# A change to a kernel

A Trainium2 kernel in Tile. Each change is traced through the code before it is run; then its result is given, and at the end why.

## The inputs

From the reference program:

~~~python
kernel_name = 'mk_pixart_resid_d2_seqx_r8_7837e1'
~~~

The reference program's inputs, by name, type and shape:

~~~text
x: float32 [16, 128, 128]
cond_1024: float32 [16, 128]
ctx_1024: float32 [16, 77, 128]
L0_xcond_attn1_wq: float32 [128, 1024]
L0_xcond_attn1_wk: float32 [128, 1024]
L0_xcond_attn1_wv: float32 [128, 1024]
L0_xcond_attn1_wo: float32 [1024, 128]
L0_xcond_attn1_bo: float32 [128]
L0_xcond_attn2_wq: float32 [128, 1024]
L0_xcond_attn2_wk: float32 [128, 1024]
L0_xcond_attn2_wv: float32 [128, 1024]
L0_xcond_attn2_wo: float32 [1024, 128]
L0_xcond_attn2_bo: float32 [128]
L0_xcond_ff_w1: float32 [128, 1024]
L0_xcond_ff_b1: float32 [1024]
L0_xcond_ff_w2: float32 [512, 128]
L0_xcond_ff_b2: float32 [128]
L0_xcond_norm1_w: float32 [128, 256]
L0_xcond_norm1_b: float32 [256]
L0_xcond_norm2_w: float32 [128, 256]
L0_xcond_norm2_b: float32 [256]
L0_xcond_norm3_w: float32 [128, 256]
L0_xcond_norm3_b: float32 [256]
L0_ffn_sg: float32 [352, 128]
L0_ffn_su: float32 [352, 128]
L0_ffn_sd: float32 [128, 352]
L0_ffn_rg: float32 [7, 352, 128]
L0_ffn_ru: float32 [7, 352, 128]
L0_ffn_rd: float32 [7, 128, 352]
L0_ffn_wr: float32 [7, 128]
L0_ffn_rb: float32 [7]
L1_xcond_q_mu: float32 [1, 1, 128]
L1_xcond_q_logsig: float32 [1, 1, 128]
L1_xcond_lnkv_g: float32 [128]
L1_xcond_lnkv_b: float32 [128]
L1_xcond_lnq_g: float32 [128]
L1_xcond_lnq_b: float32 [128]
L1_xcond_lnm_g: float32 [128]
L1_xcond_lnm_b: float32 [128]
L1_xcond_lnp_g: float32 [128]
L1_xcond_lnp_b: float32 [128]
L1_xcond_wk: float32 [128, 128]
L1_xcond_bk: float32 [128]
L1_xcond_wv: float32 [128, 128]
L1_xcond_bv: float32 [128]
L1_xcond_wq: float32 [128, 128]
L1_xcond_bq: float32 [128]
L1_xcond_wu: float32 [128, 128]
L1_xcond_bu: float32 [128]
L1_xcond_w1: float32 [128, 128]
L1_xcond_b1: float32 [128]
L1_xcond_w2: float32 [128, 128]
L1_xcond_b2: float32 [128]
L1_ffn_w_gate: float32 [128, 8]
L1_ffn_b_gate: float32 [8]
L1_ffn_W1: float32 [8, 128, 512]
L1_ffn_b1: float32 [8, 512]
L1_ffn_W2: float32 [8, 512, 128]
L1_ffn_b2: float32 [8, 128]
~~~

## The kernel

This version passes the check below. Parts that the changes do not touch are left out, as marked.

~~~python
import math
from contextlib import ExitStack
import concourse.bass as bass
import concourse.tile as tile
from concourse import mybir
from concourse._compat import with_exitstack
from concourse.ap import dram_disjoint_views
from concourse.masks import make_identity
F32 = mybir.dt.float32
I32 = mybir.dt.int32
AF = mybir.ActivationFunctionType
ALU = mybir.AluOpType
AX = mybir.AxisListType
PSUM = bass.MemoryType.PSUM
P = 128
B = 16
D = 128
NC = 77
H = 16
DH = 64
EX0 = 8
I0 = 352
EX1 = 8
M1 = 512
T_SLOTS = 3
LN_EPS = 1e-5
PARTS = ((0, 12), (12, 4))
WBUFS = 6
WT = 1156
IP = 384
def n_tiles(pairs, ne):
    return (pairs + ne * (P - 1)) // P
C_NORM = 0
C_FFB1 = 6
C_LNKV, C_LNQ, C_LNM = 14, 16, 18
C_BK, C_BV, C_BQ, C_B1S = 20, 21, 22, 23
N_COLS = 24
(R_BO1, R_BO2, R_FFB2, R_QMU, R_QLS, R_LNPG, R_LNPB, R_BU, R_B2S) = range(9)
R_COND = 9
R_SMALL = 25
N_ROWS = 25 * 128 + 23
@with_exitstack
def pixart_kernel(
    ctx: ExitStack,
    tc: tile.TileContext,
    x: bass.AP,
    ctx_tok: bass.AP,
    ctx_feat: bass.AP,
    cond_t: bass.AP,
    cols: bass.AP,
    rows: bass.AP,
    norm_w: bass.AP,
    attn_w: bass.AP,
    glu_w: bass.AP,
    moe0_w: bass.AP,
    slot_w: bass.AP,
    moe1_w: bass.AP,
    gate_w: bass.AP,
    out: bass.AP,
):
    nc = tc.nc
    V, S, G, PE = nc.vector, nc.scalar, nc.gpsimd, nc.tensor
    const = ctx.enter_context(tc.tile_pool(name="const", bufs=1))
    sm = ctx.enter_context(tc.tile_pool(name="sm", bufs=6))
    zp = ctx.enter_context(tc.tile_pool(name="zp", bufs=2))
    att_ctx = ExitStack()
    psS = att_ctx.enter_context(tc.tile_pool(name="psS", bufs=2, space=PSUM))
    psT = att_ctx.enter_context(tc.tile_pool(name="psT", bufs=2, space=PSUM))
    psM = att_ctx.enter_context(tc.tile_pool(name="psM", bufs=2, space=PSUM))
    x0 = const.tile([P, B, D], F32, name="x0")
    r = const.tile([P, B, D], F32, name="r")
    cols_sb = const.tile([P, N_COLS], F32, name="cols_sb")
    condT = const.tile([P, B], F32, name="condT")
    attc = att_ctx.enter_context(tc.tile_pool(name="attc", bufs=1))
    normw = attc.tile([P, 6, D], F32, name="normw")
    ctxT = attc.tile([P, B * NC], F32, name="ctxT")
    brow = const.tile([P, 9, D], F32, name="brow")
    srow = const.tile([P, 23], F32, name="srow")
    gluw = const.tile([P, 12, D], F32, name="gluw")
    slotw = const.tile([P, 6, D], F32, name="slotw")
    gatew = const.tile([P, 15], F32, name="gatew")
    wsh = const.tile([P, 3 * IP], F32, name="wsh")
    xr = x.rearrange("b s d -> s b d")
    dma = nc.sync.dma_start
    wpool = att_ctx.enter_context(tc.tile_pool(name="w", bufs=4))
    def load_w(src, n, name):
        t = wpool.tile([P, n], F32, name=name, tag="w")
        dma(out=t, in_=src)
        return t
    dma(out=x0[:, 0:2, :], in_=xr[:, 0:2, :])
    dma(out=cols_sb, in_=cols)
    dma(out=condT, in_=cond_t)
    dma(out=normw, in_=norm_w.rearrange("p (k d) -> p k d", d=D))
    w_att = [load_w(attn_w[0], 2048, "wa0"), load_w(attn_w[1], 2048, "wa1")]
    dma(out=brow, in_=rows[0, 0 : 9 * D].partition_broadcast(P).rearrange("p (k d) -> p k d", d=D))
    dma(out=srow, in_=rows[0, R_SMALL * D : N_ROWS].partition_broadcast(P))
    for b in range(2, B, 2):
        dma(out=x0[:, b : b + 2, :], in_=xr[:, b : b + 2, :])
    dma(out=ctxT, in_=ctx_feat)
    w_att += [load_w(attn_w[2], 2048, "wa2"), load_w(attn_w[3], 2048, "wa3")]
    dma(out=gluw, in_=glu_w.rearrange("p (k d) -> p k d", d=D))
    dma(out=gatew, in_=gate_w)
    dma(out=wsh, in_=moe0_w[0:P, :])
    dma(out=slotw, in_=slot_w.rearrange("p (k d) -> p k d", d=D))
    dram = ctx.enter_context(tc.tile_pool(name="dram", bufs=1, space=bass.MemoryType.DRAM))
    zero_sb = zp.tile([P, 4, D], F32, name="zero_sb", tag="z")
    G.memset(zero_sb, 0.0)
    def scratch(nm, nt):
        z = dram.tile([nt * P, D], F32, name=f"sorted_z{nm}")
        y = dram.tile([nt * P, D], F32, name=f"sorted_y{nm}")
        for j in range(0, nt, 4):
            n = min(4, nt - j)
            dma(out=z[j * P : (j + n) * P, :].rearrange("(k p) d -> p k d", p=P), in_=zero_sb[:, :n, :])
        return z, y
    ident = const.tile([P, P], F32, name="ident")
    make_identity(nc, ident)
    def col(i, p=P):
        return cols_sb[:p, i : i + 1]
    ada_sc = const.tile([P, 3, B], F32, name="ada_sc")
    ada_sh = const.tile([P, 3, B], F32, name="ada_sh")
    for k in range(3):
        pe = psM.tile([P, 2, B], F32, name=f"ada{k}", tag="mm")
        for j in range(2):
            PE.matmul(pe[:, j, :], lhsT=normw[:, 2 * k + j, :], rhs=condT, start=True, stop=True)
        V.tensor_scalar(ada_sc[:, k, :], pe[:, 0, :], col(C_NORM + 2 * k), 1.0, ALU.add, ALU.add)
        V.tensor_scalar(ada_sh[:, k, :], pe[:, 1, :], col(C_NORM + 2 * k + 1), None, ALU.add)
    mhalf = const.tile([P, 4], F32, name="mhalf")
    G.memset(mhalf, -0.5)
    def small(nm, tag, p, n, lane):
        return sm.tile([P, 4], F32, name=f"{tag}{nm}", tag=f"{tag}{lane}", bufs=6 if lane == "" else 2)[:p, :n]
    def rsqrt(v, p, n, nm, lane):
        y = small(nm, "y", p, n, lane)
        G.tensor_tensor(y, v, mhalf[:p, :n], ALU.pow)
        return y
    def ln_stats(src, p, n, nm, lane="", mean_of="scaled"):
        st = sm.tile([P, 4, 6], F32, name=f"st{nm}", tag=f"st{lane}", bufs=6 if lane == "" else 2)[:p, :n, :]
        for i in range(n):
            V.bn_stats(st[:, i, :], src[:, i, :])
        me, qe, mo, qo = (st[:, :, k] for k in (1, 2, 4, 5))
        dm, mean, q = (small(nm, k, p, n, lane) for k in ("dm", "mv", "qq"))
        if lane != "" and mean_of:
            G.tensor_tensor(mean, me, mo, ALU.add)
            G.tensor_scalar(mean, mean, -0.5 if mean_of == "scaled" else 0.5, None, ALU.mult)
        V.tensor_tensor(dm, me, mo, ALU.subtract)
        V.scalar_tensor_tensor(q, qe, D * LN_EPS, qo, ALU.add, ALU.add)
        V.scalar_tensor_tensor(dm, dm, 0.25, dm, ALU.mult, ALU.mult)
        V.scalar_tensor_tensor(q, q, 1.0 / D, dm, ALU.mult, ALU.add)
        rs = rsqrt(q, p, n, nm, lane)
        if lane != "":
            if mean_of == "scaled":
                G.tensor_tensor(mean, mean, rs, ALU.mult)
            return rs, mean
        V.tensor_tensor(mean, me, mo, ALU.add)
        V.tensor_scalar(mean, mean, 0.5, None, ALU.mult)
        return rs, mean
    def normalize(dst, src, rs, mean, n):
        for i in range(n):
            V.tensor_scalar(
                dst[:, i, :], src[:, i, :], mean[:, i : i + 1], rs[:, i : i + 1], ALU.subtract, ALU.mult
            )
    def scale_shift(dst, src, rs, nmr, n):
        for i in range(n):
            V.tensor_scalar(dst[:, i, :], src[:, i, :], rs[:, i : i + 1], nmr[:, i : i + 1], ALU.mult, ALU.add)
    def t_tag(g):
        return "t"
    def scale_on(dst, src, rs, n, k):
        for i in range(k):
            V.tensor_scalar(dst[:, i, :], src[:, i, :], rs[:, i : i + 1], None, ALU.mult)
        for i in range(k, n):
            S.activation(dst[:, i, :], src[:, i, :], AF.Copy, scale=rs[:, i : i + 1])
    def transpose_n(z, p, n, nm, g=0):
        t = psT.tile([P, 4, P], F32, name=f"t{nm}", tag=t_tag(g))
        for i in range(n):
            PE.transpose(t[:, i, :p], z[:, i, :], ident[:p, :p])
        return t
    def row_add(ap, k, n):
        G.tensor_tensor(ap, ap, brow[:, k, :].unsqueeze(1).to_broadcast([P, n, D]), ALU.add)
    GB = 2
    GT = GB * P
    def attn_prologue(g, ap_):
        ph, gi = divmod(g, B // GB)
        b0 = gi * GB
        rg = r[:, b0 : b0 + GB, :]
        z = zp.tile([P, 4, D], F32, name=f"za{g}", tag="z")
# ... lines 185 to 192 left out
        hT = zp.tile([P, 512], F32, name=f"ha{g}", tag="h")
# ... lines 194 to 200 left out
        nk = P if ph == 0 else NC
        kvT = hT if ph == 0 else ctxT[:, b0 * NC : (b0 + GB) * NC]
        wqk, wvo = w_att[2 * ph], w_att[2 * ph + 1]
        qT = ap_.tile([P, 8, GT], F32, name=f"q{g}", tag="q")
        kT = ap_.tile([P, 8, GT], F32, name=f"k{g}", tag="k")
        v = ap_.tile([P, GB, H, DH], F32, name=f"v{g}", tag="v")
        for dst, src, w0, n in ((qT, hT, 0, GT), (kT, kvT, 1024, GB * nk)):
            for c in range(0, 8, 2):
                pq = psM.tile([P, 2, 256], F32, name=f"pq{g}_{w0}_{c}", tag="mm")
# ... lines 210 to 213 left out
        for i in range(GB):
            for hh in range(2):
                pv = psM.tile([P, 8, DH], F32, name=f"pv{g}_{i}_{hh}", tag="mm")
# ... lines 217 to 221 left out
        return dict(ph=ph, b0=b0, nk=nk, qT=qT, kT=kT, v=v, wo=wvo, g=g)
    def scores(st, i, hg, ap_):
        nk, nm = st["nk"], f"{st['g']}_{i}_{hg}"
        ps = psS.tile([P, 2, 512], F32, name=f"s{nm}", tag="s")
# ... lines 226 to 235 left out
        mx = sm.tile([P, 2, 4], F32, name=f"mx{nm}", tag="mx")
        V.tensor_reduce(mx, pv, AX.X, ALU.max)
        e = ap_.tile([P, 2, 4, P], F32, name=f"e{nm}", tag="e", bufs=4)[:, :, :, :nk]
        V.tensor_tensor(e, pv, mx.unsqueeze(3).to_broadcast([P, 2, 4, nk]), ALU.subtract)
        S.activation(e, e, AF.Exp, scale=1.0 / math.sqrt(DH))
        ri = sm.tile([P, 2, 4], F32, name=f"ri{nm}", tag="ri")
# ... lines 242 to 245 left out
    def attend_t(st, i, hg, e, ap_):
        nk, nm = st["nk"], f"{st['g']}_{i}_{hg}"
        eT = ap_.tile([P, 2, 4, P], F32, name=f"eT{nm}", tag="eT", bufs=3)
        for par in range(2):
            t = psT.tile([P, 4, P], F32, name=f"te{nm}_{par}", tag="t")
            for j in range(4):
                PE.transpose(t[:nk, j, :], e[:, par, j, :], ident)
            (S.copy if par == 0 else V.tensor_copy)(eT[:nk, par], t[:nk])
        return eT
    def attend_v(st, i, hg, eT, oT):
        nk, nm = st["nk"], f"{st['g']}_{i}_{hg}"
        po = psM.tile([P, 4, P], F32, name=f"po{nm}", tag="mm")
        for j in range(4):
            for par in range(2):
                PE.matmul(
                    po[par * DH : (par + 1) * DH, j, :], lhsT=st["v"][:nk, i, 8 * hg + 2 * j + par, :],
                    rhs=eT[:nk, par, j, :], start=True, stop=True,
                )
        (S.copy if hg == 0 else V.tensor_copy)(oT[:, 4 * hg : 4 * hg + 4, :], po)
    def attn_project(st, i, oT):
        b = st["b0"] + i
        y = psM.tile([P, D], F32, name=f"ya{st['g']}_{i}", tag="mm")
        for c in range(8):
            PE.matmul(
                y, lhsT=oT[:, c, :], rhs=st["wo"][:, 1024 + c * D : 1024 + (c + 1) * D],
                start=(c == 0), stop=(c == 7),
            )
        V.tensor_tensor(r[:, b, :], y, r[:, b, :], ALU.add)
    def norm_t(g, nm):
        rg = r[:, 4 * g : 4 * g + 4, :]
        rs, mean = ln_stats(rg, P, 4, nm)
        z = zp.tile([P, 4, D], F32, name=f"z{nm}", tag="z")
        normalize(z, rg, rs, mean, 4)
        return transpose_n(z, P, 4, nm, g)
    def glu_prologue(g):
        t = norm_t(g, f"gl{g}")
        hT = zp.tile([P, 512], F32, name=f"hg{g}", tag="h")
# ... lines 283 to 288 left out
        rg = r[:, 4 * g : 4 * g + 4, :]
# ... lines 290 to 292 left out
    def token_major(y, lhs, rhs, n):
        for t in range(4):
            for c in range(n):
                PE.matmul(
                    y[:, t, :], lhsT=lhs(c)[:, t * P : (t + 1) * P], rhs=rhs(c),
                    start=(c == 0), stop=(c == n - 1),
                )
    NG = 2 * B // GB
    ap_ = att_ctx.enter_context(tc.tile_pool(name="att", bufs=2))
    if True:
# ... lines 303 to 307 left out
        for n, (g, i) in enumerate(units):
# ... lines 309 to 317 left out
            oT = ap_.tile([P, 8, P], F32, name=f"oT{g}_{i}", tag="oT")
# ... lines 319 to 326 left out
    psS = ctx.enter_context(tc.tile_pool(name="psS2", bufs=3, space=PSUM))
    psX = ctx.enter_context(tc.tile_pool(name="psX", bufs=1, space=PSUM))
    psT = psM = ctx.enter_context(tc.tile_pool(name="psL", bufs=1, space=PSUM))
    def t_tag(g):
        return f"mm{g}"
    def wide(nm):
        return psS.tile([P, 512], F32, name=nm, tag="s")
    ph = ctx.enter_context(tc.tile_pool(name="ph", bufs=2))
    wt = ctx.enter_context(tc.tile_pool(name="wt", bufs=WBUFS))
    rt = ctx.enter_context(tc.tile_pool(name="rt", bufs=1))
    slp = ctx.enter_context(tc.tile_pool(name="slp", bufs=1))
    ctxn = slp.tile([NC, B, D], F32, name="ctxn")
    dma(out=ctxn, in_=ctx_tok.rearrange("b n d -> n b d"))
    cb = slp.tile([P, B, D], F32, name="cb")
# ... lines 341 to 344 left out
    def glu_body(g, hT):
        u = ph.tile([P, 4, 512], F32, name=f"u{g}", tag="act")
        for c in range(4):
            ps = {}
            for j in (1, 0):
                ps[j] = wide(f"glu{g}_{c}_{j}")
                PE.matmul(ps[j], lhsT=gluw[:, 4 * j + c, :], rhs=hT, start=True, stop=True)
            ge = ph.tile([P, 512], F32, name=f"ge{g}_{c}", tag="gate")
            S.activation(ge, ps[1], AF.Gelu, bias=col(C_FFB1 + 4 + c))
            V.scalar_tensor_tensor(u[:, c, :], ps[0], col(C_FFB1 + c), ge, ALU.add, ALU.mult)
        y = psX.tile([P, 4, D], F32, name=f"yg{g}", tag="x")
        token_major(y, lambda c: u[:, c, :], lambda c: gluw[:, 8 + c, :], 4)
        rg = r[:, 4 * g : 4 * g + 4, :]
        V.tensor_tensor(rg, y, rg, ALU.add)
    def one_hot_max(lg, ne, nm, oh, lane):
        m = small(nm, "m", P, 4, lane)
        V.tensor_reduce(m, lg, AX.X, ALU.max)
        V.tensor_tensor(oh, lg, m.unsqueeze(2).to_broadcast([P, 4, ne]), ALU.is_equal)
        desc = srow[:, 23 - ne : 23].unsqueeze(1).to_broadcast([P, 4, ne])
        V.tensor_tensor(oh, oh, desc, ALU.mult)
        f = small(nm, "f", P, 4, lane)
        V.tensor_reduce(f, oh, AX.X, ALU.max)
        V.tensor_tensor(oh, oh, f.unsqueeze(2).to_broadcast([P, 4, ne]), ALU.is_equal)
        return m
    def router(i, zT, w0, ne, bias0, nm):
        pl = psM.tile([P, 4, 8], F32, name=f"pl{nm}", tag=t_tag(i))
        for t in range(4):
            PE.matmul(pl[:, t, :ne], lhsT=zT[:, t * P : (t + 1) * P], rhs=gatew[:, w0 : w0 + ne], start=True, stop=True)
        lg = sm.tile([P, 4, 8], F32, name=f"lg{nm}", tag=f"lg{i}", bufs=1)[:, :, :ne]
        V.tensor_tensor(lg, pl[:, :, :ne], srow[:, bias0 : bias0 + ne].unsqueeze(1).to_broadcast([P, 4, ne]), ALU.add)
        return lg
    before = rt.tile([P, P], F32, name="before")
    G.memset(before, 1.0)
    G.affine_select(
        out=before, in_=before, compare_op=ALU.is_gt, fill=0.0, base=0, pattern=[[1, P]], channel_multiplier=-1
    )
    ones = rt.tile([P, P], F32, name="ones")
    G.memset(ones, 1.0)
    NTM = n_tiles(2 * PARTS[0][1] * P, EX0 - 1)
    tile0 = rt.tile([P, NTM], F32, name="tile0")
    G.iota(tile0, pattern=[[P, NTM]], base=0, channel_multiplier=0, allow_small_or_imprecise_dtypes=True)
    w_issue = []
    class Routed:
        def __init__(self, kind, part, ne, nk, w, w0):
            self.nm = nm = f"{kind}{part}_"
            self.part, self.ne, self.nk, self.w, self.w0 = part, ne, nk, w, w0
            self.chained = False
            self.then = None
            self.ws = []
            self.b0, self.nb = PARTS[part]
            nb = self.nb
            self.nt = n_tiles(nk * nb * P, ne)
            self.sz, self.sy = scratch(nm, self.nt)
            self.z = self.tile([P, nb, D], "z")
            self.oh = self.tile([P, nk, nb, ne], "oh")
            self.any = self.tile([P, nb + 1, ne], "any")
            self.cum = self.tile([P, nb + 1, ne], "cum")
            self.wk = self.tile([P, nk, nb], "wk")
            V.memset(self.any[:, nb, :], 0.0)
            V.memset(self.cum[:, 0, :], 0.0)
        def tile(self, shape, tag, dt=F32):
            return rt.tile(shape, dt, name=f"{tag}{self.nm}", tag=f"{tag}{self.part}")
        def group(self, i):
            return slice(4 * i, 4 * i + 4)
        def normed(self, i, nm):
            g = self.b0 // 4 + i
            rg = r[:, 4 * g : 4 * g + 4, :]
            rs, mean = ln_stats(rg, P, 4, nm, g)
            z = self.z[:, self.group(i), :]
            scale_shift(z, rg, rs, mean, 4)
            t = transpose_n(z, P, 4, nm, g)
            zT = rt.tile([P, 512], F32, name=f"zT{nm}", tag="zT", bufs=3)
            S.copy(zT, t.rearrange("p a b -> p (a b)"))
            return zT
        def count(self, i):
            for b in range(4 * i, 4 * i + 4):
                V.tensor_tensor(self.cum[:, b + 1, :], self.cum[:, b, :], self.any[:, b, :], ALU.add)
        def sort(self):
            nm, ne, nk, nt, nb = self.nm, self.ne, self.nk, self.nt, self.nb
            pr = psM.tile([P, nb + 1, ne], F32, name=f"rank{nm}", tag=t_tag(self.b0 // 4))
            PE.matmul(pr, lhsT=before, rhs=self.any, start=True, stop=False)
            PE.matmul(pr, lhsT=ones, rhs=self.cum, start=False, stop=True)
            ci = rt.tile([P, ne], I32, name=f"ci{nm}", tag="ci")
            V.tensor_scalar(ci, pr[:, nb, :], float(P - 1), None, ALU.add)
            V.tensor_scalar(ci, ci, 7, 7, ALU.logical_shift_right, ALU.logical_shift_left)
            sc = [rt.tile([P, 16], F32, name=f"sc{nm}{k}", tag=f"sc{k}") for k in range(4)]
            for t in sc:
                V.memset(t[:, :8], 0.0)
            V.tensor_copy(sc[0][:, 8 : 8 + ne], ci)
            for k in range(3):
                V.tensor_tensor(
                    sc[k + 1][:, 8 : 8 + ne], sc[k][:, 8 : 8 + ne], sc[k][:, 8 - (1 << k) : 8 + ne - (1 << k)], ALU.add
                )
            ends, starts = sc[3][:, 8 : 8 + ne], sc[3][:, 7 : 7 + ne]
            past = rt.tile([P, NTM, 8], F32, name=f"past{nm}", tag="past")[:1, :nt, :ne]
            V.tensor_tensor(
                past, tile0[:1, :nt].unsqueeze(2).to_broadcast([1, nt, ne]),
                ends[:1].unsqueeze(1).to_broadcast([1, nt, ne]), ALU.is_ge,
            )
            te = rt.tile([1, NTM], F32, name=f"te{nm}", tag="te")[:, :nt]
            V.tensor_reduce(te, past, AX.X, ALU.add)
            self.row = self.tile([1, nt], "row", I32)
            V.tensor_scalar(te, te, float(ne - 1), float(P), ALU.min, ALU.mult)
            V.tensor_scalar(self.row, te, float(self.w0), None, ALU.add)
            at = rt.tile([P, nb, ne], F32, name=f"at{nm}", tag="at")
            V.tensor_tensor(at, pr[:, :nb, :], starts.unsqueeze(1).to_broadcast([P, nb, ne]), ALU.add)
            V.tensor_tensor(self.oh, self.oh, at.unsqueeze(1).to_broadcast([P, nk, nb, ne]), ALU.mult)
            sl = rt.tile([P, nk, nb], F32, name=f"sl{nm}", tag="sl")
            V.tensor_reduce(sl, self.oh, AX.X, ALU.add)
            self.slot = self.tile([P, nk * nb], "slot", I32)
            V.tensor_copy(self.slot, sl.rearrange("p k b -> p (k b)"))
        def weights(self):
            j = len(self.ws)
            if j == self.nt:
                if self.then:
                    self.then.weights()
                return
            w = wt.tile([P, WT], F32, name=f"w{self.nm}{j}", tag="w")
            with tc.issue_after(w_issue[-1]) if w_issue else ExitStack():
                row = nc.sync.value_load(
                    self.row[0:1, j : j + 1], min_val=self.w0, max_val=self.w0 + (self.ne - 1) * P
                )
                w_issue.append(dma(out=w[:, : self.w.shape[1]], in_=self.w[bass.ds(row, P), :]).ins)
            self.ws.append(w)
        def scatter(self):
            if not self.chained:
                for _ in range(WBUFS - 1):
                    self.weights()
            nb = self.nb
            views = dram_disjoint_views(self.sz, self.nk * nb)
            for n in range(self.nk * nb):
                G.indirect_dma_start(
                    out=views[n], out_offset=bass.IndirectOffsetOnAxis(ap=self.slot[:, n : n + 1], axis=0),
                    in_=self.z[:, n % nb, :], in_offset=None,
                )
        def tiles(self, up, down):
            nt, zs, zT, acts = self.nt, {}, {}, {}
            def turn(j, t):
                if j % 4 == 0:
                    n = min(4, nt - j)
                    zs[0] = rt.tile([P, 4, D], F32, name=f"zs{self.nm}{j}", tag="zs", bufs=3)
                    dma(
                        out=zs[0][:, :n, :],
                        in_=self.sz[j * P : (j + n) * P, :].rearrange("(k p) d -> p k d", p=P),
                    )
                PE.transpose(t, zs[0][:, j % 4, :], ident)
                zT[j] = ph.tile([P, P], F32, name=f"zTn{self.nm}{j}", tag="zTn", bufs=3)
                S.copy(zT[j], t)
            def finish(j):
                y = psX.tile([P, D], F32, name=f"yn{self.nm}{j}", tag="x")
                ys = ph.tile([P, D], F32, name=f"ys{self.nm}{j}", tag="ysn", bufs=4)
                down(self.ws[j], acts[j], y, ys)
                self.weights()
                nc.scalar.dma_start(out=self.sy[j * P : (j + 1) * P, :], in_=ys)
            turn(0, psX.tile([P, P], F32, name=f"tn{self.nm}", tag="x"))
            for j in range(nt + 1):
                steps = up(self.ws[j], zT[j], f"{self.nm}{j}") if j < nt else None
                if steps:
                    spare = next(steps)
                if j + 1 < nt:
                    turn(j + 1, spare)
                if steps:
                    acts[j] = next(steps)
                if j >= 1:
                    finish(j - 1)
        def combine(self, i):
            for b in range(4 * i, 4 * i + 4):
                for k in range(self.nk):
                    yb = ph.tile([P, D], F32, name=f"yg{self.nm}{b}_{k}", tag="ygn", bufs=4)
                    n = k * self.nb + b
                    G.indirect_dma_start(
                        out=yb, out_offset=None, in_=self.sy,
                        in_offset=bass.IndirectOffsetOnAxis(ap=self.slot[:, n : n + 1], axis=0),
                    )
                    rb = r[:, self.b0 + b, :]
                    V.scalar_tensor_tensor(rb, yb, self.wk[:, k, b : b + 1], rb, ALU.mult, ALU.add)
    def moe0_route(R, i):
        nm, gs, g = f"{R.nm}{i}", R.group(i), R.b0 // 4 + i
        zT = R.normed(i, nm)
        ne = EX0 - 1
        lg = router(g, zT, 0, ne, 0, nm)
        m1 = one_hot_max(lg, ne, f"a{nm}", R.oh[:, 0, gs, :], g)
        oh1, oh2 = R.oh[:, 0, gs, :], R.oh[:, 1, gs, :]
        lg2 = sm.tile([P, 4, 8], F32, name=f"lg2{nm}", tag=f"lg2{g}", bufs=1)[:, :, :ne]
        V.scalar_tensor_tensor(lg2, oh1, -3e38, lg, ALU.mult, ALU.add)
        m2 = one_hot_max(lg2, ne, f"b{nm}", oh2, g)
        V.tensor_tensor(R.any[:, gs, :], oh1, oh2, ALU.add)
        R.count(i)
        th = small(nm, "th", P, 4, g)
        V.tensor_tensor(th, m1, m2, ALU.subtract)
        S.activation(th, th, AF.Tanh, scale=0.5)
        V.tensor_scalar(R.wk[:, 0, gs], th, 0.5, 0.5, ALU.mult, ALU.add)
        V.tensor_scalar(R.wk[:, 1, gs], th, -0.5, 0.5, ALU.mult, ALU.add)
        return zT
    def silu_gate(a, gate, up, nm, n):
        th = ph.tile([P, 512], F32, name=f"th{nm}", tag="gate")[:, :n]
        S.activation(th, gate, AF.Tanh, scale=0.5)
        gs = ph.tile([P, 512], F32, name=f"gs{nm}", tag="gate2")[:, :n]
        V.scalar_tensor_tensor(gs, th, 1.0, gate, ALU.add, ALU.mult)
        V.scalar_tensor_tensor(a, gs, 0.5, up, ALU.mult, ALU.mult)
    def moe0_shared(R, i, zT):
        g = R.b0 // 4 + i
        a = ph.tile([P, 3, 512], F32, name=f"ma{g}", tag="act")
        for c in range(3):
            ps = [wide(f"gu{g}_{c}_{j}") for j in range(2)]
            for j in range(2):
                w = j * IP + c * P
                PE.matmul(ps[j], lhsT=wsh[:, w : w + P], rhs=zT, start=True, stop=True)
            silu_gate(a[:, c, :], ps[0], ps[1], f"s{g}_{c}", 512)
        y = psX.tile([P, 4, D], F32, name=f"ym{g}", tag="x")
        token_major(y, lambda c: a[:, c, :], lambda c: wsh[:, 2 * IP + c * D : 2 * IP + (c + 1) * D], 3)
        rg = r[:, 4 * g : 4 * g + 4, :]
        V.tensor_tensor(rg, y, rg, ALU.add)
    def moe0_up(w, zT, nm):
        ps = []
        for j in range(2):
            ps.append(wide(f"gu{nm}_{j}"))
            for c in range(3):
                k = j * IP + c * P
                PE.matmul(ps[j][:, c * P : (c + 1) * P], lhsT=w[:, k : k + P], rhs=zT, start=True, stop=True)
            if j == 0:
                yield ps[0][:, IP:]
        a = ph.tile([P, IP], F32, name=f"a{nm}", tag="acts", bufs=3)
        silu_gate(a, ps[0][:, :IP], ps[1][:, :IP], nm, IP)
        yield a
    def moe0_down(w, a, y, ys):
        for c in range(3):
            PE.matmul(
                y, lhsT=a[:, c * P : (c + 1) * P], rhs=w[:, 2 * IP + c * D : 2 * IP + (c + 1) * D],
                start=(c == 0), stop=(c == 2),
            )
        S.copy(ys, y)
    W_K, W_V, W_QT, W_U, W_1, W_2 = range(6)
    skT = slp.tile([P, B * NC], F32, name="skT")
    vu = slp.tile([NC, B, D + 1], F32, name="vu")
    slots = slp.tile([P, B, D], F32, name="slots")
    eqs = slp.tile([P, D], F32, name="eqs")
    lc = slp.tile([NC, B], F32, name="lc")
    w1g = slp.tile([P, D], F32, name="w1g")
    center = slp.tile([P, P], F32, name="center")
    b1g = slp.tile([P, 1], F32, name="b1g")
    SC = math.sqrt(D)
    def slot_context(g):
        b0, n = 4 * g, 4 * NC
        cg = ctxn[:, b0 : b0 + 4, :]
        rs, mean = ln_stats(cg, NC, 4, f"c{g}", g)
        z = zp.tile([P, 4, D], F32, name=f"zc{g}", tag="z")[:NC]
        scale_shift(z, cg, rs, mean, 4)
        t = transpose_n(z, NC, 4, f"c{g}", g)
        xT = zp.tile([P, 512], F32, name=f"hc{g}", tag="h")[:, :n]
        V.tensor_scalar(
            xT.rearrange("p (b n) -> p b n", n=NC), t[:, :, :NC], col(C_LNKV), col(C_LNKV + 1), ALU.mult, ALU.add
        )
        pk = psM.tile([P, 512], F32, name=f"pk{g}", tag=t_tag(g))
        PE.matmul(pk[:, :n], lhsT=slotw[:, W_K, :], rhs=xT, start=True, stop=True)
        kT = ph.tile([P, 512], F32, name=f"kT{g}", tag="gate2")[:, :n]
        V.tensor_scalar(kT, pk[:, :n], col(C_BK), -SC, ALU.add, ALU.mult)
        pq = psM.tile([P, 512], F32, name=f"pkq{g}", tag=t_tag(g))
        PE.matmul(pq[:, :n], lhsT=slotw[:, W_QT, :], rhs=kT, start=True, stop=True)
        kq = ph.tile([P, 512], F32, name=f"kq{g}", tag="gate")[:, :n]
        S.copy(kq, pq[:, :n])
        gq = ph.tile([P, 512], F32, name=f"gq{g}", tag="gate")[:, :n]
        V.tensor_scalar(gq, pq[:, :n], col(C_LNQ), None, ALU.mult)
        pg = psM.tile([P, 512], F32, name=f"pkg{g}", tag=t_tag(g))
        PE.matmul(pg[:, :n], lhsT=center, rhs=gq, start=True, stop=True)
        S.copy(skT[:, b0 * NC : b0 * NC + n], pg[:, :n])
        pc = psM.tile([P, 512], F32, name=f"plc{g}", tag=t_tag(g))[:NC, :4]
        for i in range(4):
            tk = slice(i * NC, (i + 1) * NC)
            PE.matmul(pc[:, i : i + 1], lhsT=kT[:, tk], rhs=col(C_BQ), start=True, stop=False)
            PE.matmul(pc[:, i : i + 1], lhsT=kq[:, tk], rhs=col(C_LNQ + 1), start=False, stop=True)
        V.tensor_copy(lc[:, b0 : b0 + 4], pc)
        pv = psM.tile([P, 512], F32, name=f"pvs{g}", tag=t_tag(g))
        PE.matmul(pv[:, :n], lhsT=slotw[:, W_V, :], rhs=xT, start=True, stop=True)
        vT = ph.tile([P, 512], F32, name=f"vT{g}", tag="gate")[:, :n]
        V.tensor_scalar(vT, pv[:, :n], col(C_BV), None, ALU.add)
        pu = psM.tile([P, 4, D], F32, name=f"pu{g}", tag=t_tag(g))
        for i in range(4):
            PE.matmul(pu[:NC, i, :], lhsT=vT[:, i * NC : (i + 1) * NC], rhs=slotw[:, W_U, :], start=True, stop=True)
        V.tensor_tensor(
            vu[:, b0 : b0 + 4, 0:D], pu[:NC], brow[:NC, R_BU, :].unsqueeze(1).to_broadcast([NC, 4, D]), ALU.add
        )
    def slot_prologue():
        G.memset(vu[:, :, D : D + 1], 1.0)
        G.tensor_tensor(cb, cb, brow[:, R_B2S, :].unsqueeze(1).to_broadcast([P, B, D]), ALU.add)
        V.tensor_scalar(center, ident, 1.0 / D, None, ALU.subtract)
        w1 = ph.tile([P, D], F32, name="w1", tag="gate")
        V.tensor_scalar(w1, slotw[:, W_1, :], col(C_LNM), None, ALU.mult)
        pw = psM.tile([P, 512], F32, name="pw1", tag=t_tag(0))[:, :D]
        PE.matmul(pw, lhsT=center, rhs=w1, start=True, stop=True)
        V.tensor_copy(w1g, pw)
        pb = psM.tile([P, 512], F32, name="pb1", tag=t_tag(0))[:, :1]
        PE.matmul(pb, lhsT=slotw[:, W_1, :], rhs=col(C_LNM + 1), start=True, stop=True)
        V.tensor_scalar(b1g, pb, col(C_B1S), None, ALU.add)
        S.activation(eqs, brow[:, R_QLS, :], AF.Exp)
        for g in range(4):
            slot_context(g)
    def slot_init(g):
        sl, rg = slots[:, 4 * g : 4 * g + 4, :], r[:, 4 * g : 4 * g + 4, :]
        rs, mean = ln_stats(rg, P, 4, f"n{g}", g)
        scale_shift(sl, rg, rs, mean, 4)
        V.tensor_tensor(sl, sl, eqs.unsqueeze(1).to_broadcast([P, 4, D]), ALU.mult)
        row_add(sl, R_QMU, 4)
    def work(g, nm, shape=(P, 512)):
        return spool.tile(list(shape), F32, name=nm, tag=f"w{g}")
    def slot_norm_t(g, nm):
        sl = slots[:, 4 * g : 4 * g + 4, :]
        rs, _ = ln_stats(sl, P, 4, nm, g, "")
        z = work(g, f"z{nm}", [P, 4, D])
        scale_on(z, sl, rs, 4, 2)
        t = transpose_n(z, P, 4, nm, g)
        hT = work(g, f"h{nm}")
        S.copy(hT, t.rearrange("p a b -> p (a b)"))
        return hT
    def slot_query(it, g):
        return slot_norm_t(g, f"q{it}_{g}")
    def slot_attend(it, g, qT):
        nm, b0 = f"{it}_{g}", 4 * g
        pl = psM.tile([P, 4, P], F32, name=f"pls{nm}", tag=t_tag(g))[:NC]
# ... lines 664 to 680 left out
    def slot_update(it, g, e):
        nm, b0 = f"{it}_{g}", 4 * g
        for h in range(2):
            pu = psM.tile([P, 2, D + 1], F32, name=f"su{nm}_{h}", tag=t_tag(g))
            for i in range(2):
                k = 2 * h + i
                PE.matmul(pu[:, i, :], lhsT=e[:, k, :], rhs=vu[:, b0 + k, :], start=True, stop=True)
            ri = small(f"{nm}_{h}", "sru", P, 2, g)
            V.reciprocal(ri, pu[:, :, D])
            for i in range(2):
                sl = slots[:, b0 + 2 * h + i, :]
                V.scalar_tensor_tensor(sl, pu[:, i, 0:D], ri[:, i : i + 1], sl, ALU.mult, ALU.add)
    def slot_mlp_in(it, g):
        hT = slot_norm_t(g, f"m{it}_{g}")
        sl = slots[:, 4 * g : 4 * g + 4, :]
        G.tensor_tensor(sl, sl, cb[:, 4 * g : 4 * g + 4, :], ALU.add)
        return hT
    def slot_mlp(it, g, hT):
        nm = f"{it}_{g}"
        sl = slots[:, 4 * g : 4 * g + 4, :]
        p1 = psM.tile([P, 512], F32, name=f"p1{nm}", tag=t_tag(g))
        PE.matmul(p1, lhsT=w1g, rhs=hT, start=True, stop=True)
        ge = work(g, f"sge{nm}")
        S.activation(ge, p1, AF.Gelu, bias=b1g)
        y = psM.tile([P, 4, D], F32, name=f"ys{nm}", tag=t_tag(g))
        yf = y.rearrange("p a d -> p (a d)")
        PE.matmul(yf, lhsT=ident, rhs=sl.rearrange("p a d -> p (a d)"), start=True, stop=False)
        for t in range(4):
            PE.matmul(y[:, t, :], lhsT=ge[:, t * P : (t + 1) * P], rhs=slotw[:, W_2, :], start=False, stop=(t == 3))
        return y
    def slot_close(it, g, y):
        nm = f"p{it}_{g}"
        rs, mean = ln_stats(y, P, 4, nm, g, "plain")
        t = work(g, f"y{nm}", [P, 4, D])
        for i in range(4):
            V.scalar_tensor_tensor(t[:, i, :], y[:, i, :], mean[:, i : i + 1], brow[:, R_LNPG, :], ALU.subtract, ALU.mult)
        for i in range(4):
            sl = slots[:, 4 * g + i, :]
            V.scalar_tensor_tensor(sl, t[:, i, :], rs[:, i : i + 1], brow[:, R_LNPB, :], ALU.mult, ALU.add)
    def moe1_route(R, i):
        nm, gs, g = f"{R.nm}{i}", R.group(i), R.b0 // 4 + i
        zT = R.normed(i, nm)
        lg = router(g, zT, 7, EX1, 7, nm)
        m = one_hot_max(lg, EX1, nm, R.oh[:, 0, gs, :], g)
        V.tensor_copy(R.any[:, gs, :], R.oh[:, 0, gs, :])
        R.count(i)
        ex = sm.tile([P, 4, 8], F32, name=f"ex{nm}", tag=f"lg2{g}", bufs=1)
        V.tensor_tensor(ex, lg, m.unsqueeze(2).to_broadcast([P, 4, EX1]), ALU.subtract)
        S.activation(ex, ex, AF.Exp)
        pm = R.wk[:, 0, gs]
        V.tensor_reduce(pm, ex, AX.X, ALU.add)
        V.reciprocal(pm, pm)
    def moe1_up(w, zT, nm):
        acts = []
        for j in range(2):
            ps = wide(f"h1{nm}_{j}")
            spare = ps[:, 3 * P :]
            for c in range(2):
                k = (2 * j + c) * P
                PE.matmul(ps[:, c * P : (c + 1) * P], lhsT=w[:, k : k + P], rhs=zT, start=True, stop=True)
            a = ph.tile([P, 2, P], F32, name=f"a{nm}_{j}", tag=f"acts{j}", bufs=3)
            for c in range(2):
                src, b1 = ps[:, c * P : (c + 1) * P], 2 * M1 + 2 * j + c
                if j == 0:
                    S.activation(a[:, c, :], src, AF.Relu, bias=w[:, b1 : b1 + 1])
                else:
                    V.tensor_scalar(a[:, c, :], src, w[:, b1 : b1 + 1], 0.0, ALU.add, ALU.max)
                acts.append(a[:, c, :])
            if j == 0:
                yield spare
        yield acts
    def moe1_down(w, a, y, ys):
        for c in range(4):
            PE.matmul(y, lhsT=a[c], rhs=w[:, M1 + c * D : M1 + (c + 1) * D], start=(c == 0), stop=(c == 3))
        V.tensor_tensor(ys, y, w[:, 2 * M1 + 4 : 2 * M1 + 4 + D], ALU.add)
    spool = ctx.enter_context(tc.tile_pool(name="sp", bufs=2))
    outr = out.rearrange("b s d -> s b d")
    def slot_turns(part, ready):
        b0, nb = PARTS[part]
        gs = range(b0 // 4, (b0 + nb) // 4)
        qs, es, hs, ys = {}, {}, {}, {}
        for it in range(T_SLOTS):
            for g in gs:
                if it == 0:
                    ready(g - b0 // 4)
                    slot_init(g)
                qs[g] = slot_query(it, g)
            for g in gs:
                es[g] = slot_attend(it, g, qs[g])
            for g in gs:
                slot_update(it, g, es[g])
                hs[g] = slot_mlp_in(it, g)
            for g in gs:
                ys[g] = slot_mlp(it, g, hs[g])
            for g in gs:
                slot_close(it, g, ys[g])
            yield
        for g in gs:
            rg = r[:, 4 * g : 4 * g + 4, :]
            V.tensor_tensor(rg, rg, slots[:, 4 * g : 4 * g + 4, :], ALU.add)
        yield
    def glu(g):
        if g < 3:
            glu_h[g + 1] = glu_prologue(g + 1)
        glu_body(g, glu_h[g])
    def sort(R, route):
        z = [route(R, i) for i in range(R.nb // 4)]
        R.sort()
        R.scatter()
        return z
    m0 = [Routed("m", p, EX0 - 1, 2, moe0_w, P) for p in range(2)]
    m1 = [Routed("n", p, EX1, 1, moe1_w, 0) for p in range(2)]
    for m in (m0, m1):
        m[0].then, m[1].chained = (m[1], True) if m is m0 else (None, False)
    for g in range(3):
        glu(g)
    zA = sort(m0[0], moe0_route)
    glu(3)
    for i in range(3):
        moe0_shared(m0[0], i, zA[i])
    zB = sort(m0[1], moe0_route)
    m0[0].tiles(moe0_up, moe0_down)
    moe0_shared(m0[1], 0, zB[0])
    m0[1].tiles(moe0_up, moe0_down)
    slot_prologue()
    sA, sB = slot_turns(0, m0[0].combine), slot_turns(1, m0[1].combine)
    for _ in range(T_SLOTS + 1):
        next(sA)
    for _ in range(T_SLOTS + 1):
        next(sB)
    for p in range(2):
        sort(m1[p], moe1_route)
        m1[p].tiles(moe1_up, moe1_down)
    for p in range(2):
        for i in range(PARTS[p][1] // 4):
            m1[p].combine(i)
            b0 = PARTS[p][0] + 4 * i
            dma(out=outr[:, b0 : b0 + 4, :], in_=r[:, b0 : b0 + 4, :])
def _layout(a):
    import numpy as np
    cat = np.concatenate
    def chunks(w):
        return cat(np.split(w, w.shape[0] // P, axis=0), axis=1)
    def column(*vs):
        return cat([v.reshape(-1, P).T for v in vs], axis=1)
    l0, l1 = "L0_xcond_", "L1_xcond_"
    cols = column(
# ... lines 828 to 830 left out
    rows = cat(
        [a[l0 + n].ravel() for n in ("attn1_bo", "attn2_bo", "ff_b2")]
        + [a[l1 + n].ravel() for n in ("q_mu", "q_logsig", "lnp_g", "lnp_b", "bu", "b2")]
        + [a["cond_1024"].ravel(), a["L0_ffn_rb"], a["L1_ffn_b_gate"], np.arange(8, 0, -1, dtype=np.float32)]
    )[None]
    attn = []
    for k in ("attn1_", "attn2_"):
        attn.append(cat([a[l0 + k + "wq"], a[l0 + k + "wk"]], axis=1))
        attn.append(cat([a[l0 + k + "wv"], chunks(a[l0 + k + "wo"])], axis=1))
    f = "L0_ffn_"
    gs = [a[f + "sg"], *a[f + "rg"]]
    us = [a[f + "su"], *a[f + "ru"]]
    ds = [a[f + "sd"], *a[f + "rd"]]
    def wide(w):
        return cat([w, np.zeros((w.shape[0], IP - I0), np.float32)], axis=1)
    moe0 = [cat([wide(g.T), wide(u.T), chunks(wide(d).T)], axis=1) for g, u, d in zip(gs, us, ds)]
    moe1 = [
        cat([w1, chunks(w2), b1.reshape(-1, P).T, np.broadcast_to(b2, (P, D))], axis=1)
        for w1, w2, b1, b2 in zip(*[a["L1_ffn_" + n] for n in ("W1", "W2", "b1", "b2")])
    ]
# ... lines 851 to 865 left out
def kernel(**inputs):
# ... lines 867 to 873 left out
    for name, v in _layout({k: _np.asarray(v) for k, v in inputs.items()}).items():
        v = _np.ascontiguousarray(v)
        arrays[f"in_{name}_dram"] = v
        args.append(nc.dram_tensor(f"in_{name}_dram", v.shape, _mybir.dt.from_np(v.dtype), kind="ExternalInput").ap())
    args.append(nc.dram_tensor("out_0_dram", (B, P, D), _mybir.dt.float32, kind="ExternalOutput").ap())
# ... lines 879 to 883 left out
~~~

## The check

Each version is built for the chip and then run in the instruction-level simulator with its race detector on. The run must end, and the outputs must be finite and agree with the reference within bounds. A version can fail by a data race, a semaphore race, a deadlock, NaN or inf, wrong values, a read of memory that it has not written, or a refusal by the build. The simulator fills memory that was never written with NaN and refuses most reads of bytes that still belong to an earlier tile. Tile gives a tile its slot at its first write; tiles of one tag take their slots in the order in which the code first writes them, while other ready work may be reordered; a deadlock over slots is found when the kernel is built.

## Change 1, to the kernel above

~~~diff
--- before.py
+++ after.py
@@ -27,6 +27,8 @@
 PARTS = ((0, 12), (12, 4))
 WBUFS = 6
 WT = 1156
+ZW = D + 4
+Y_PAD = 2 * max(nb for _, nb in PARTS) * P
 IP = 384
 def n_tiles(pairs, ne):
     return (pairs + ne * (P - 1)) // P
@@ -103,11 +105,16 @@
     dma(out=wsh, in_=moe0_w[0:P, :])
     dma(out=slotw, in_=slot_w.rearrange("p (k d) -> p k d", d=D))
     dram = ctx.enter_context(tc.tile_pool(name="dram", bufs=1, space=bass.MemoryType.DRAM))
-    zero_sb = zp.tile([P, 4, D], F32, name="zero_sb", tag="z")
+    y_row = const.tile([P, Y_PAD // P + 1], F32, name="y_row")
+    G.iota(
+        y_row, pattern=[[P, Y_PAD // P + 1]], base=0, channel_multiplier=1, allow_small_or_imprecise_dtypes=True
+    )
+    zero_sb = zp.tile([P, 4, ZW], F32, name="zero_sb", tag="zero", bufs=1)
     G.memset(zero_sb, 0.0)
+    G.tensor_copy(zero_sb[:, :, D], y_row[:, Y_PAD // P :].to_broadcast([P, 4]))
     def scratch(nm, nt):
-        z = dram.tile([nt * P, D], F32, name=f"sorted_z{nm}")
-        y = dram.tile([nt * P, D], F32, name=f"sorted_y{nm}")
+        z = dram.tile([nt * P, ZW], F32, name=f"sorted_z{nm}")
+        y = dram.tile([Y_PAD + P, D], F32, name=f"result_y{nm}")
         for j in range(0, nt, 4):
             n = min(4, nt - j)
             dma(out=z[j * P : (j + n) * P, :].rearrange("(k p) d -> p k d", p=P), in_=zero_sb[:, :n, :])
@@ -383,6 +390,7 @@
     NTM = n_tiles(2 * PARTS[0][1] * P, EX0 - 1)
     tile0 = rt.tile([P, NTM], F32, name="tile0")
     G.iota(tile0, pattern=[[P, NTM]], base=0, channel_multiplier=0, allow_small_or_imprecise_dtypes=True)
+    parts_z = {}
     w_issue = []
     class Routed:
         def __init__(self, kind, part, ne, nk, w, w0):
@@ -395,11 +403,14 @@
             nb = self.nb
             self.nt = n_tiles(nk * nb * P, ne)
             self.sz, self.sy = scratch(nm, self.nt)
-            self.z = self.tile([P, nb, D], "z")
+            if self.nk == 2:
+                z = parts_z[part] = self.tile([P, 2, nb, ZW], "z")
+                V.tensor_copy(z[:, :, :, D], y_row[:, : 2 * nb].rearrange("p (k b) -> p k b", k=2))
+            self.z = parts_z[part]
             self.oh = self.tile([P, nk, nb, ne], "oh")
             self.any = self.tile([P, nb + 1, ne], "any")
             self.cum = self.tile([P, nb + 1, ne], "cum")
-            self.wk = self.tile([P, nk, nb], "wk")
+            self.wk = self.tile([P, nb], "wk")
             V.memset(self.any[:, nb, :], 0.0)
             V.memset(self.cum[:, 0, :], 0.0)
         def tile(self, shape, tag, dt=F32):
@@ -410,11 +421,13 @@
             g = self.b0 // 4 + i
             rg = r[:, 4 * g : 4 * g + 4, :]
             rs, mean = ln_stats(rg, P, 4, nm, g)
-            z = self.z[:, self.group(i), :]
+            z = self.z[:, 0, self.group(i), :D]
             scale_shift(z, rg, rs, mean, 4)
             t = transpose_n(z, P, 4, nm, g)
             zT = rt.tile([P, 512], F32, name=f"zT{nm}", tag="zT", bufs=3)
             S.copy(zT, t.rearrange("p a b -> p (a b)"))
+            if self.nk == 2:
+                G.tensor_copy(self.z[:, 1, self.group(i), :D], z)
             return zT
         def count(self, i):
             for b in range(4 * i, 4 * i + 4):
@@ -471,31 +484,37 @@
                 for _ in range(WBUFS - 1):
                     self.weights()
             nb = self.nb
+            self.wrote = dram_disjoint_views(self.sy, self.nt)
             views = dram_disjoint_views(self.sz, self.nk * nb)
             for n in range(self.nk * nb):
                 G.indirect_dma_start(
                     out=views[n], out_offset=bass.IndirectOffsetOnAxis(ap=self.slot[:, n : n + 1], axis=0),
-                    in_=self.z[:, n % nb, :], in_offset=None,
+                    in_=self.z[:, n // nb, n % nb, :], in_offset=None,
                 )
         def tiles(self, up, down):
-            nt, zs, zT, acts = self.nt, {}, {}, {}
+            nt, zs, zT, acts, to = self.nt, {}, {}, {}, {}
             def turn(j, t):
                 if j % 4 == 0:
                     n = min(4, nt - j)
-                    zs[0] = rt.tile([P, 4, D], F32, name=f"zs{self.nm}{j}", tag="zs", bufs=3)
+                    zs[j // 4] = rt.tile([P, 4, ZW], F32, name=f"zs{self.nm}{j}", tag="zs", bufs=3)
                     dma(
-                        out=zs[0][:, :n, :],
+                        out=zs[j // 4][:, :n, :],
                         in_=self.sz[j * P : (j + n) * P, :].rearrange("(k p) d -> p k d", p=P),
                     )
-                PE.transpose(t, zs[0][:, j % 4, :], ident)
+                    to[j // 4] = rt.tile([P, 4], I32, name=f"to{self.nm}{j}", tag="to", bufs=3)
+                    V.tensor_copy(to[j // 4][:, :n], zs[j // 4][:, :n, D])
+                PE.transpose(t, zs[j // 4][:, j % 4, :D], ident)
                 zT[j] = ph.tile([P, P], F32, name=f"zTn{self.nm}{j}", tag="zTn", bufs=3)
                 S.copy(zT[j], t)
             def finish(j):
                 y = psX.tile([P, D], F32, name=f"yn{self.nm}{j}", tag="x")
                 ys = ph.tile([P, D], F32, name=f"ys{self.nm}{j}", tag="ysn", bufs=4)
-                down(self.ws[j], acts[j], y, ys)
+                down(self.ws[j], acts[j], y, ys, zs[j // 4][:, j % 4, D + 1 : D + 2])
                 self.weights()
-                nc.scalar.dma_start(out=self.sy[j * P : (j + 1) * P, :], in_=ys)
+                G.indirect_dma_start(
+                    out=self.wrote[j], out_offset=bass.IndirectOffsetOnAxis(ap=to[j // 4][:, j % 4 : j % 4 + 1], axis=0),
+                    in_=ys, in_offset=None,
+                )
             turn(0, psX.tile([P, P], F32, name=f"tn{self.nm}", tag="x"))
             for j in range(nt + 1):
                 steps = up(self.ws[j], zT[j], f"{self.nm}{j}") if j < nt else None
@@ -508,16 +527,18 @@
                 if j >= 1:
                     finish(j - 1)
         def combine(self, i):
-            for b in range(4 * i, 4 * i + 4):
-                for k in range(self.nk):
-                    yb = ph.tile([P, D], F32, name=f"yg{self.nm}{b}_{k}", tag="ygn", bufs=4)
-                    n = k * self.nb + b
-                    G.indirect_dma_start(
-                        out=yb, out_offset=None, in_=self.sy,
-                        in_offset=bass.IndirectOffsetOnAxis(ap=self.slot[:, n : n + 1], axis=0),
-                    )
-                    rb = r[:, self.b0 + b, :]
-                    V.scalar_tensor_tensor(rb, yb, self.wk[:, k, b : b + 1], rb, ALU.mult, ALU.add)
+            g = self.b0 // 4 + i
+            for k in range(self.nk):
+                y = ph.tile([P, 4, D], F32, name=f"yg{self.nm}{i}_{k}", tag="ygn", bufs=3)
+                n = (k * self.nb + 4 * i) * P
+                dma(out=y, in_=self.sy[n : n + 4 * P, :].rearrange("(b p) d -> p b d", p=P))
+                if self.nk == 2:
+                    rg = r[:, 4 * g : 4 * g + 4, :]
+                    V.tensor_tensor(rg, rg, y, ALU.add)
+                    continue
+                for j in range(4):
+                    rb = r[:, 4 * g + j, :]
+                    V.scalar_tensor_tensor(rb, y[:, j, :], self.wk[:, 4 * i + j : 4 * i + j + 1], rb, ALU.mult, ALU.add)
     def moe0_route(R, i):
         nm, gs, g = f"{R.nm}{i}", R.group(i), R.b0 // 4 + i
         zT = R.normed(i, nm)
@@ -533,8 +554,8 @@
         th = small(nm, "th", P, 4, g)
         V.tensor_tensor(th, m1, m2, ALU.subtract)
         S.activation(th, th, AF.Tanh, scale=0.5)
-        V.tensor_scalar(R.wk[:, 0, gs], th, 0.5, 0.5, ALU.mult, ALU.add)
-        V.tensor_scalar(R.wk[:, 1, gs], th, -0.5, 0.5, ALU.mult, ALU.add)
+        for k in range(2):
+            V.tensor_scalar(R.z[:, k, gs, D + 1], th, 0.5 - k, 0.5, ALU.mult, ALU.add)
         return zT
     def silu_gate(a, gate, up, nm, n):
         th = ph.tile([P, 512], F32, name=f"th{nm}", tag="gate")[:, :n]
@@ -567,17 +588,17 @@
         a = ph.tile([P, IP], F32, name=f"a{nm}", tag="acts", bufs=3)
         silu_gate(a, ps[0][:, :IP], ps[1][:, :IP], nm, IP)
         yield a
-    def moe0_down(w, a, y, ys):
+    def moe0_down(w, a, y, ys, wk):
         for c in range(3):
             PE.matmul(
                 y, lhsT=a[:, c * P : (c + 1) * P], rhs=w[:, 2 * IP + c * D : 2 * IP + (c + 1) * D],
                 start=(c == 0), stop=(c == 2),
             )
-        S.copy(ys, y)
+        S.activation(ys, y, AF.Copy, scale=wk)
     W_K, W_V, W_QT, W_U, W_1, W_2 = range(6)
     skT = slp.tile([P, B * NC], F32, name="skT")
     vu = slp.tile([NC, B, D + 1], F32, name="vu")
-    slots = slp.tile([P, B, D], F32, name="slots")
+    slots = x0
     eqs = slp.tile([P, D], F32, name="eqs")
     lc = slp.tile([NC, B], F32, name="lc")
     w1g = slp.tile([P, D], F32, name="w1g")
@@ -727,7 +748,7 @@
         ex = sm.tile([P, 4, 8], F32, name=f"ex{nm}", tag=f"lg2{g}", bufs=1)
         V.tensor_tensor(ex, lg, m.unsqueeze(2).to_broadcast([P, 4, EX1]), ALU.subtract)
         S.activation(ex, ex, AF.Exp)
-        pm = R.wk[:, 0, gs]
+        pm = R.wk[:, gs]
         V.tensor_reduce(pm, ex, AX.X, ALU.add)
         V.reciprocal(pm, pm)
     def moe1_up(w, zT, nm):
@@ -749,7 +770,7 @@
             if j == 0:
                 yield spare
         yield acts
-    def moe1_down(w, a, y, ys):
+    def moe1_down(w, a, y, ys, _):
         for c in range(4):
             PE.matmul(y, lhsT=a[c], rhs=w[:, M1 + c * D : M1 + (c + 1) * D], start=(c == 0), stop=(c == 3))
         V.tensor_tensor(ys, y, w[:, 2 * M1 + 4 : 2 * M1 + 4 + D], ALU.add)
@@ -800,12 +821,12 @@
         moe0_shared(m0[0], i, zA[i])
     zB = sort(m0[1], moe0_route)
     m0[0].tiles(moe0_up, moe0_down)
-    moe0_shared(m0[1], 0, zB[0])
-    m0[1].tiles(moe0_up, moe0_down)
     slot_prologue()
     sA, sB = slot_turns(0, m0[0].combine), slot_turns(1, m0[1].combine)
     for _ in range(T_SLOTS + 1):
         next(sA)
+    moe0_shared(m0[1], 0, zB[0])
+    m0[1].tiles(moe0_up, moe0_down)
     for _ in range(T_SLOTS + 1):
         next(sB)
     for p in range(2):
~~~

### Trace

1. The hunks, in order.
- `ZW` = 132 and `Y_PAD` = 2·12·128 = 3072 are added.
- New `y_row` [128,25] by iota. `zero_sb` widens to 132 under tag "zero", and column D is set to a pad row. The DRAM `z` widens, and `y` has 3200 rows.
- `parts_z` is added. `z` becomes [P,2,nb,132], made by m0 and shared with m1, with column D written at init. `wk` becomes [P,nb].
- `normed` writes `z[:,0,…,:D]` and copies it to k=1 on GpSimd.
- `scatter` sends whole 132-wide rows. `wrote` holds views of `sy`.
- `tiles`: `zs` is indexed by j//4, new tag "to", and `finish` becomes an indirect scatter.
- `combine` becomes a plain load, tag "ygn" [P,4,D] bufs 3.
- `moe0_route` writes the weight into column D+1, and `moe0_down` scales by it.
- `slots = x0`. The `pm` index changes, and `moe1_down` takes an extra argument.
- `moe0_shared(m0[1],…)` and `m0[1].tiles` move to after the sA turns.

2. Row numbers. `y_row[p,c]` = p + 128c. `z[:,k,b,D]` takes c = k·nb + b. `combine` reads rows from `n = (k * self.nb + 4 * i) * P` with layout "(b p) d", so row (k·nb+4i+b)·128+p. The two agree. Part 0, k=1, i=2 gives n = 20·128 = 2560, ending at 3072. Pad rows are 3072+p, below 3200. m1 uses k=0 only, c = b, which is also right.

3. Pad destinations. A pad entry at partition p of a tile goes to 3072+p. Within one `finish` DMA the indices are unique: real rows are distinct and pad rows differ by p.

4. Do different `finish` DMAs write the same bytes? Part 0 has nt = (3072+7·127)//128 = 30, so 3840 sorted rows hold 3072 real pairs and 768 pad entries. These 768 entries land on 128 rows, so several DMAs write the same pad row. They go through `self.wrote = dram_disjoint_views(self.sy, self.nt)`, whose name declares the views disjoint, and they are not. The Trainium skill, "DMA: Bandwidth & Descriptors", says that sharing a queue or engine does not order two DMAs. Nothing printed makes scatter j+1 wait on scatter j. A chain exists through "ysn" bufs=4: scatter j+4 follows the release of ys j. The trailing all-pad tiles are adjacent, and each writes all of 3072..3199. The values are never read, but these are unordered write-write accesses. Whether the detector sees through the views depends on `dram_disjoint_views`, which is not printed. This is a possible data race, met in `m0[0].tiles`.

5. Who writes each byte that `scatter` reads? The read is `in_=self.z[:, n // nb, n % nb, :]`, all 132 columns. The writers of `z` are:
- columns 0..127 for k=0: `scale_shift(z, rg, rs, mean, 4)`;
- columns 0..127 for k=1: `G.tensor_copy(self.z[:, 1, self.group(i), :D], z)`;
- column 128: `V.tensor_copy(z[:, :, :, D], …)`;
- column 129: `V.tensor_scalar(R.z[:, k, gs, D + 1], …)`.
Columns 130 and 131 have no writer. No memset covers `z`, and only `any` and `cum` are memset in `__init__`.

6. What do those bytes hold? `z` lives in pool `rt`, which is opened after the attention phase. The pools `attc`, `w` and `att` belong to `att_ctx`. The PSUM pools are reopened (3+1+4 banks after 4+2+2), so `att_ctx` must be closed in the omitted lines 319 to 326. `rt` therefore probably sits on space that attention tiles used. The `att` pool alone holds q, k and v at 8 KiB × 2 each, e at 16 KiB, eT at 12 KiB and oT at 8 KiB, which is 84 KiB. `w` adds 32 KiB and `attc` about 8 KiB. After them `ph`, `wt` (27 KiB) and `rt` are laid in the same range. The first scatter, n=0 of m0 part 0, reads bytes 520..527 of row `z[:,0,0,:]` on all 128 partitions. Either they still belong to an earlier tile and the simulator refuses the read, or they were never written and carry NaN.

7. The NaN case followed on. If such reads were tolerated, the NaN would go to `sz` columns 130 and 131 and then to `zs`. Downstream reads are `:D`, `D` and `D + 1 : D + 2`, so no output sees it. It is still a read of unwritten memory by a DMA, on every schedule. It precedes every `finish`, because `turn(0)` loads `sz` after the scatters.

8. Space. The growth per partition:
- `z`: 2·16·528 = 16896 against 8192, +8.5 KiB;
- "zero": 2112 B;
- "ygn": 6144 against 2048, +4 KiB;
- `zs`: +192 B.
The `slots` tile goes, −8 KiB. The net is about +7 KiB. The total cannot be formed with allocations left out, so a refusal is possible but not shown.

9. The moved block and slots. `zB[0]` is the fourth "zT" tile with bufs=3. It needs zA[0] released, and `moe0_shared(m0[0], 0, …)` does that earlier. It is now held through the sA turns, which allocate no "zT". The first m1 "zT" comes after `moe0_shared(m0[1],…)`, so no cycle forms.
Weights: 5 loads in `scatter`, then one per `finish`. Loads 5..29 take finishes 0..24, and finishes 25..29 chain 5 loads of m0[1]. These hold 5 of 6 "w" slots across sA, which uses none. `wsh` is a const tile. The sA turns touch r groups 0..2, and the moved `moe0_shared` touches group 3 before sB reads it.

10. Lifetimes of `zs` and `to`. `zs[j // 4]` now lives until `finish`. At j=3, `turn(4)` allocates `zs[1]` while `zs[0]` waits for `finish(3)` at j=4. At j=7, `zs[2]` is allocated with `zs[1]` live. At most two are live out of three slots, and the same holds for "to".

11. Operands. The `S.activation` Copy reads PSUM with an SBUF pointer scale [P,1], which is legal for ScalarE. The GpSimd copies touch only SBUF. `to` converts fp32 values up to 3199 to int32 exactly. Pad rows carry weight 0 from the `zero_sb` memset. For m1 the stale column D+1 is ignored by `moe1_down`.

12. `slots = x0`. `slot_init` overwrites each group before reading it. Whether omitted lines read `x0` late cannot be seen, since `attn_prologue`, `glu_prologue` and `slot_attend` are partly left out. The printed lines show no such read. `combine` reads `self.sy` by its base name after writes through `wrote`. The same base-after-view pattern needs the builder's tracking, which is not printed.

13. Ranking. The read of `z` columns 130..131 is certain on every schedule and comes at the first scatter of `sort(m0[0], …)`, before any pad-row write. The overlap on rows 3072..3199 comes later and depends on the unseen view handling. The forecast is a refused read of bytes that `z` never wrote. A pass remains possible if the DMA read is tolerated, and a data race is the next candidate.

Verdict before the run: it reads memory that it has not written, or goes out of bounds (chance of passing: 35 in 100).

### Result

The version read memory that it had not written, or went out of bounds.

~~~text
RuntimeError: Attempt to read data for sbuf tensor zm0__4482 (id: 535) accessed memory that's potentially conflicting with
  - v6_1671 (line 213, id: 228)
  - v14_3743 (line 213, id: 457)
~~~

## Trying a fix

Step 5 found it: `zm0_` in the message is the tile `z` of `m0[0]`, whose columns 130 and 131 have no writer, and `v6`, `v14` are attention tiles formerly there. `ZW = D + 4` set it off. The repair must leave no unwritten column; narrowing `ZW` covers both parts.

~~~diff
--- before.py
+++ after.py
@@ -28,5 +28,5 @@
 WBUFS = 6
 WT = 1156
-ZW = D + 4
+ZW = D + 2
 Y_PAD = 2 * max(nb for _, nb in PARTS) * P
 IP = 384
~~~

With 130 columns, `:D`, `D` and `D + 1` are all written before either part's scatter, and no printed line uses a column beyond them. Rows become 520 bytes, still aligned to fp32, and every tile of width `ZW` shrinks. The main risk is the fault of step 4: scatters of different tiles write the same pad rows through `self.wrote`, whose views leave them unordered. The detector may now report that. Chance of passing: 58 in 100.

The patched version failed with a data race.

~~~text
RaceCondition: Single-core race (core 0)
WRITE(result_ym0__4473) without proper synchronization with prior op WRITE(result_ym0__4473) that updates DMASW6_49 to 96, but this WRITE only waited on DMASW6_49 >= 80. Both are SDMA packets (numbered per (queue, engine) ring, over the whole run, in the order their producers registered them): prior is packet #46 on SWDGE queue 0 (qPoolDynamic) engine 13; current is packet #47 on SWDGE queue 0 (qPoolDynamic) engine 13: same ring (engine 13), but no packet from #46 up to (not including) #47 carries DMB or WB, and a bit on the later packet itself orders nothing before it. Remedy: DMB or WB on th [cut]
[cut]
~~~

### A second try, on top of the first

The unwritten read is gone; the race of step 4, which it hid, now shows. Both writes go to `result_ym0_`, the `self.sy` of `m0[0]`: packets 46 and 47 on the ring of engine 13, the later waiting for 80 of `DMASW6_49` where the earlier completes at 96. The message is cut after that. Its 30 tiles hold 3840 rows for 3072 pairs, so 768 pad entries share the 128 rows from `Y_PAD` on; two tiles with a pad at one partition `p` both write row 3072 + p. One ring does not order a write after an earlier write. `self.wrote = dram_disjoint_views(self.sy, self.nt)` asserts a disjointness that holds only for real rows, so no wait is made. The repair can order these scatters. Naming `self.sy` itself does so for all four `Routed` objects, whereas separate pad rows per tile would need a different fill for each tile. The `views` of `self.sz` stay, since its slots are distinct.

~~~diff
--- before.py
+++ after.py
@@ -485,5 +485,4 @@
                     self.weights()
             nb = self.nb
-            self.wrote = dram_disjoint_views(self.sy, self.nt)
             views = dram_disjoint_views(self.sz, self.nk * nb)
             for n in range(self.nk * nb):
@@ -513,5 +512,5 @@
                 self.weights()
                 G.indirect_dma_start(
-                    out=self.wrote[j], out_offset=bass.IndirectOffsetOnAxis(ap=to[j // 4][:, j % 4 : j % 4 + 1], axis=0),
+                    out=self.sy, out_offset=bass.IndirectOffsetOnAxis(ap=to[j // 4][:, j % 4 : j % 4 + 1], axis=0),
                     in_=ys, in_offset=None,
                 )
~~~

Each scatter now names the whole of `self.sy`, so Tile makes it wait for the previous one, and `combine` reads the same base. The chain runs in program order and scatter j needs nothing from scatter j + 1, so the four `ysn` slots still turn over without a cycle. No space is added. What remains is a fault in the later phases, such as wrong values after the reordered `moe0_shared`, which neither run may have reached; the printed order shows none. Chance of passing: 83 in 100.

The patched version passed the check.

The run confirms both patches together in the simulator; the patched version was not run on a chip. The second cures the race by ordering the scatters, but adds more order than needed: two that share no pad row now wait as well, so their overlap is given up. By the code, separate pad rows per tile, from a longer `y_row`, more rows in `self.sy` and a fill per tile of `sz`, would keep it. `ZW = D + 2` drops only the unused columns.

## Why change 1 failed

The first rule is the simulator's, confirmed by the first message: most reads of bytes that still belong to an earlier tile are refused, this DMA's among them. Before the change `z` had `D` columns and `scale_shift` wrote all of them. With `ZW = D + 2` every column has a writer, so the foreign read is removed, not hidden.

The second rule is that one ring does not order a write after an earlier write, and nothing orders writes across engines, so two DMAs that write the same bytes need a wait. The race report confirms it for one ring; the printed part names no rows, and that they are the pad rows follows from the code. Before the change each tile stored its own rows of `self.sy`.

By the code, only the checker objects to either. The stale columns travel to `sz` and `zs`, where only `:D`, `D` and `D + 1 : D + 2` are read, and `combine` never reads a pad row.

The trace in hindsight. Step 5 decided the first fault by listing the writers of `z` column by column. Step 6 rested on left-out lines for the closing of `att_ctx`; the first message settles that `rt` reuses attention space and that the read is refused. Step 4 found the second fault, which the race report and the pass of the patched version bear out; it left open whether the detector sees through `dram_disjoint_views`, and it does. The build accepted the kernel, which closes the space doubt of step 8. The doubts of step 12, over left-out lines and the tracking of `self.sy`, raised no fault in the patched version.

To carry over. When a tile is widened to carry extra columns and a DMA moves whole rows of it, list the writer of every column up to the new width. Padding columns with no writer are read too, and in a pool that reuses freed space they can still belong to earlier tiles. When views are declared disjoint, count the dummy rows as well: rows that nobody reads still race if two unordered DMAs write them.
